# A change to a kernel

A Trainium2 kernel in raw Bass. Each change is traced through the code before it is run; then its result is given, and at the end why.

## The inputs

From the reference program:

~~~python
kernel_name = 'mk_macaron_d1_jaxref_r8_a003cd'
_drawn_inputs = setup_inputs
def setup_inputs(seed: int=0):
    np.random.seed(seed)
    _w = jnp.asarray
    def _L0_attn_setup():
        import jax, jax.numpy as jnp
        import numpy as np
        B, T = (4, 256)
        D_MODEL = 128
        N_HEADS = 8
        HEAD_DIM = 32
        KV_LRANK = 64
        def _orthogonalize_per_head(w):
            chunks = w.reshape(N_HEADS, HEAD_DIM, D_MODEL)
            def ns(m):
                A = m @ m.T
                Bm = 1.5 * jnp.eye(HEAD_DIM, dtype=m.dtype) - 0.5 * A
                return Bm @ m
            return jax.vmap(ns)(chunks).reshape(w.shape)
        key = jax.random.key(seed)
        ks = jax.random.split(key, 6)
        def lin(k, out_dim, in_dim):
            bound = 1.0 / np.sqrt(in_dim)
            return jax.random.uniform(k, (out_dim, in_dim), jnp.float32, -bound, bound)
        Wq = _orthogonalize_per_head(lin(ks[0], N_HEADS * HEAD_DIM, D_MODEL))
        return {'x': jax.random.normal(ks[1], (B, T, D_MODEL), jnp.float32), 'Wq': Wq, 'Wkv_down': lin(ks[2], KV_LRANK, D_MODEL), 'Wk_up': lin(ks[3], N_HEADS * HEAD_DIM, KV_LRANK), 'Wv_up': lin(ks[4], N_HEADS * HEAD_DIM, KV_LRANK), 'Wo': lin(ks[5], D_MODEL, N_HEADS * HEAD_DIM)}
    _L0_attn_in = _L0_attn_setup()
    def _L0_ffn_setup():
        import jax, jax.numpy as jnp
        import numpy as np
        B, S, D, H, O, E, K = (4, 256, 128, 256, 128, 8, 2)
        key = jax.random.key(seed)
        ks = jax.random.split(key, 8)
        x = jax.random.normal(ks[0], (B, S, D), dtype=jnp.float32)
        gate_w = jax.random.uniform(ks[1], (E, D), dtype=jnp.float32, minval=-1, maxval=1) * np.sqrt(6.0 / D)
        gate_b = jnp.zeros((E,), dtype=jnp.float32)
        w1 = jax.random.uniform(ks[2], (E, D, H), dtype=jnp.float32, minval=-1, maxval=1) * np.sqrt(6.0 / D)
        b1 = jnp.zeros((E, H), dtype=jnp.float32)
        w2 = jax.random.uniform(ks[3], (E, H, O), dtype=jnp.float32, minval=-1, maxval=1) * np.sqrt(6.0 / H)
        b2 = jnp.zeros((E, O), dtype=jnp.float32)
        return {'x': x, 'gate_w': gate_w, 'gate_b': gate_b, 'w1': w1, 'b1': b1, 'w2': w2, 'b2': b2}
    _L0_ffn_in = _L0_ffn_setup()
    _d = {'L0_attn_x': _L0_attn_in['x'], 'L0_attn_Wq': _L0_attn_in['Wq'], 'L0_attn_Wkv_down': _L0_attn_in['Wkv_down'], 'L0_attn_Wk_up': _L0_attn_in['Wk_up'], 'L0_attn_Wv_up': _L0_attn_in['Wv_up'], 'L0_attn_Wo': _L0_attn_in['Wo'], 'L0_ffn_gate_w': _L0_ffn_in['gate_w'], 'L0_ffn_gate_b': _L0_ffn_in['gate_b'], 'L0_ffn_w1': _L0_ffn_in['w1'], 'L0_ffn_b1': _L0_ffn_in['b1'], 'L0_ffn_w2': _L0_ffn_in['w2'], 'L0_ffn_b2': _L0_ffn_in['b2']}
    _x0 = _d['L0_attn_x']
    _d['L0_attn_x'] = jax.random.normal(jax.random.fold_in(jax.random.key(seed), 1), (16, 512, 128), dtype=_x0.dtype)
    del _x0
    return _d
def setup_inputs(seed=0):
    import zlib
    import numpy as np
    out = dict(_drawn_inputs(seed))
    spreads = {'L0_ffn_gate_b': (0.0, 0.1), 'L0_ffn_b1': (0.0, 0.1), 'L0_ffn_b2': (0.0, 0.1)}
    factors = {'L0_attn_Wq': 4.04, 'L0_attn_Wk_up': 3.886}
    for name, (base, spread) in spreads.items():
        noise = np.random.default_rng([zlib.crc32(name.encode()), seed]).standard_normal(out[name].shape)
        drawn = base * np.exp(spread * noise) if base else spread * noise
        out[name] = jnp.asarray(drawn.astype(out[name].dtype))
    for name, factor in factors.items():
        out[name] = (out[name] * factor).astype(out[name].dtype)
    return out
~~~

## The kernel

This version passes the check below.

~~~python
from contextlib import ExitStack
import concourse.bass as bass
from concourse import mybir
from concourse.alu_op_type import AluOpType as ALU
F32 = mybir.dt.float32
F32R = mybir.dt.float32r
I32 = mybir.dt.int32
ACT = mybir.ActivationFunctionType
AX = mybir.AxisListType
P = 128
EPS = 1e-5
RSQRT_MAGIC = 0x5F3759DF
NEWTON_STEPS = 3
EXPERTS, UNITS = 8, 16
TILES, HEADS, GROUP = 4, 8, 4
GROUPS = HEADS // GROUP
LAG = 3
def turn_steps(t, batches):
    slots = [[] for _ in range(2 * UNITS)]
    def put(slot, stage, batch, name, k=0):
        if 0 <= batch < batches:
            slots[slot].append((stage, batch, name, k))
    for half, stage, b in ((0, "A", t), (UNITS, "C", t - 2)):
        for u in range(UNITS):
            if u % 2 == 0 and u // 2 + 1 < EXPERTS:
                put(half + u, stage, b, "gb", u // 2 + 1)
            put(half + u, stage, b, "h", u)
            if u >= LAG:
                put(half + u, stage, b, "y", u - LAG)
    for half, stage, b in ((UNITS, "A", t), (0, "C", t - 3)):
        for i in range(LAG):
            put(half + i, stage, b, "y", UNITS - LAG + i)
        put(half + LAG - 1, stage, b, "fix")
        put(half + 5, stage, b, "back")
    put(6, "C", t - 3, "store")
    put(UNITS + 5, "A", t + 1, "load")
    b = t - 1
    for n in range(2):
        put(2 + n, "B", b, "v", n)
    for n in range(HEADS * TILES):
        put(n // 2, "B", b, "max", n)
    put(10, "B", b, "mrow", 0)
    put(UNITS + 2, "B", b, "mrow", 1)
    for n in range(HEADS * TILES):
        put(UNITS + n // 2, "B", b, "s", n)
    late = [(3, "pv", 0), (5, "pv", 1), (7, "pv", 2), (9, "pv", 3), (12, "sum", 0), (13, "pv", 4), (14, "pv", 5),
            (15, "pv", 6), (17, "pv", 7), (21, "sum", 1), (23, "wo", 0), (24, "back", 0)]
    for g, start in enumerate((5, 15)):
        for kt in range(1, TILES):
            late += [(start + 2 * (kt - 1) + j // 2, "add", (g * TILES + kt) * GROUP + j) for j in range(GROUP)]
    for at, name, k in late:
        if at < UNITS:
            put(UNITS + at, "B", b, name, k)
        else:
            put(at - UNITS, "B", b - 1, name, k)
    for at, stage, b in ((8, "C", t - 2), (UNITS + 8, "A", t + 1)):
        put(at, stage, b, "norm")
        put(at + 2, stage, b, "xT")
        put(at + 4, stage, b, "logits")
        put(at + 6, stage, b, "gT")
        put(at + 7, stage, b, "gb", 0)
    put(UNITS + 6, "B", t, "norm")
    put(UNITS + 8, "B", t, "xT")
    for g, at in enumerate((9, 13)):
        put(UNITS + at, "B", t, "q", g)
        put(UNITS + at + 1, "B", t, "k", g)
    return [step for slot in slots for step in slot]
def start_steps():
    return [("A", 0, n, 0) for n in ("load", "norm", "xT", "logits", "gT", "gb")]
ADDS = {
    "d_full": {"xT": 1, "logits": 2, "gT": 1, "h": 1, "back": 1, "q": 1, "k": 1, "max": 1, "mrow": 1, "sum": 1},
    "a_full": {"gb": 1, "v": 1, "s": 1, "wo": 1},
    "xn_done": {"norm": 1},
    "lg_done": {"logits": 1},
    "ex_done": {"logits": 1},
    "g_done": {"logits": 1},
    "hh_done": {"h": 1},
    "hl_done": {"h": 1},
    "y_used": {"y": 1},
    "y_full": {"fix": 1},
    "yT_done": {"fix": 1},
    "q_stacked": {"q": 16 * 3 * GROUP},
    "k_stacked": {"k": 16 * 3 * GROUP},
    "m_stacked": {"mrow": 32},
    "p_used": {"pv": 1},
    "p_added": {"add": 1},
    "o_read": {"sum": 1},
    "o_done": {"sum": 1},
    "x_in": {"load": 16},
    "x_out": {"store": 16},
}
ADDS["d_done"] = ADDS["d_full"]
ADDS["a_done"] = ADDS["a_full"]
def macaron_kernel(nc, x, wq, wkv_down, wk_up, wv_up, wo, gate_w, gate_b, w1, b1, w2, b2, out):
    BATCHES, TOKENS, D = x.shape
    HID = w1.shape[2]
    RANK = wkv_down.shape[0]
    HD = wq.shape[0]
    DH = HD // HEADS
    SCALE = float(DH) ** -0.5
    assert D == P and TOKENS == TILES * P and HID == 2 * P and HD == GROUPS * P and w1.shape[0] == EXPERTS
    STACK = 3 * DH
    KROWS = STACK + 2
    GROWS = 72
    D_RING, A_RING, X_RING = 3, 3, 4
    H_RING, GB_RING, P_RING = 4, 4, TILES
    FIRST_LOOPED, LAST_LOOPED = 3, BATCHES - 2
    LOOPS = LAST_LOOPED - FIRST_LOOPED + 1
    turns = [turn_steps(t, BATCHES) for t in range(BATCHES + 3)]
    before = start_steps() + [st for t in range(FIRST_LOOPED) for st in turns[t]]
    body = turns[FIRST_LOOPED]
    after = [st for t in range(LAST_LOOPED + 1, BATCHES + 3) for st in turns[t]]
    per_body = {sem: sum(adds.get(st[2], 0) for st in body) for sem, adds in ADDS.items()}
    assert per_body["d_full"] % D_RING == 0 and per_body["a_full"] % A_RING == 0
    counts = {}
    for sem, adds in ADDS.items():
        n = 0
        for st in start_steps() + [st for steps in turns for st in steps]:
            n += adds.get(st[2], 0)
            if st[2] in adds:
                counts[sem, st] = n
    with ExitStack() as ctx:
        def sb(name, shape, dt=F32):
            return ctx.enter_context(nc.sbuf_tensor(name, shape, dt))
        def sem(name):
            return ctx.enter_context(nc.semaphore(name))
        X = sb("X", [P, X_RING, TILES, D])
        w1h, w1l = sb("w1h", [P, EXPERTS * HID], F32R), sb("w1l", [P, EXPERTS * HID], F32R)
        w2h, w2l = sb("w2h", [P, UNITS, D], F32R), sb("w2l", [P, UNITS, D], F32R)
        wqkv_h, wqkv_l = sb("wqkv_h", [P, 3, HD], F32R), sb("wqkv_l", [P, 3, HD], F32R)
        wo_h, wo_l = sb("wo_h", [P, GROUPS, D], F32R), sb("wo_l", [P, GROUPS, D], F32R)
        gw_h, gw_l = sb("gw_h", [P, EXPERTS], F32R), sb("gw_l", [P, EXPERTS], F32R)
        neg_b1 = sb("neg_b1", [P, UNITS])
        b1_masked = sb("b1_masked", [P, UNITS, EXPERTS])
        gate_bias = sb("gate_bias", [P, TILES, EXPERTS])
        first_wins = sb("first_wins", [P, TILES, EXPERTS])
        b2_sb = sb("b2_sb", [EXPERTS, D])
        corr_f = sb("corr_f", [EXPERTS, D])
        corr = sb("corr", [GROWS, D], F32R)
        pick = sb("pick", [GROWS, EXPERTS, P], F32R)
        ident = sb("ident", [P, P])
        ones = sb("ones", [P, DH])
        stats, mv = sb("stats", [P, TILES, 6]), sb("mv", [P, TILES, 2])
        veps, rstd, nt = sb("veps", [P, TILES]), sb("rstd", [P, TILES]), sb("nt", [P, TILES])
        half_bits = sb("half_bits", [P, TILES], I32)
        xn = {s: sb("xn" + s, [P, TILES, D]) for s in "ABC"}
        xT_h = {s: sb("xT_h" + s, [P, TOKENS], F32R) for s in "ABC"}
        xT_l = {s: sb("xT_l" + s, [P, TOKENS], F32R) for s in "ABC"}
        lg, ex, pr = (sb(n, [P, TILES, EXPERTS]) for n in ("lg", "ex", "pr"))
        eq, cand, one1, one2, pr2, G = (sb(n, [P, TILES, EXPERTS]) for n in ("eq", "cand", "one1", "one2", "pr2", "G"))
        mx, sm, rs, m1, s1, m2, s2 = (sb(n, [P, TILES]) for n in ("mx", "sm", "rs", "m1", "s1", "m2", "s2"))
        gT = {s: sb("gT" + s, [GROWS, TOKENS], F32R) for s in "AC"}
        gb = sb("gb", [P, GB_RING, TOKENS])
        hg = sb("hg", [P, H_RING, TOKENS])
        hh, hl = sb("hh", [P, H_RING, TOKENS], F32R), sb("hl", [P, H_RING, TOKENS], F32R)
        yT, yT_B = sb("yT", [P, TOKENS]), sb("yT_B", [P, TOKENS])
        nat_h, nat_l = sb("nat_h", [P, 2, TOKENS], F32R), sb("nat_l", [P, 2, TOKENS], F32R)
        qs, ks = sb("qs", [KROWS, HEADS, TOKENS], F32R), sb("ks", [KROWS, HEADS, TOKENS], F32R)
        V = sb("V", [P, TILES, HD])
        neg_m = sb("neg_m", [P, TILES, HEADS])
        mrow_h, mrow_l = sb("mrow_h", [GROUP, TOKENS], F32R), sb("mrow_l", [GROUP, TOKENS], F32R)
        probs = sb("probs", [P, P_RING, GROUP, TOKENS])
        rden, o_n = sb("rden", [P, TOKENS]), sb("o_n", [P, TOKENS])
        o_h, o_l = sb("o_h", [P, GROUPS, TOKENS], F32R), sb("o_l", [P, GROUPS, TOKENS], F32R)
        pick_f = hg[0:GROWS, 0:2, :].rearrange("p a n -> p (a n)").rearrange("p (e n) -> p e n", e=EXPERTS)
        up_T = hg[0:RANK, 2, :]
        w1_raw = probs[:, 0, :, :].rearrange("p a n -> p (a n)")
        w2_raw = probs[:, 1, :, :].rearrange("p a n -> p (a n)").rearrange("p (u d) -> p u d", u=UNITS)
        wq_raw = probs[:, 2, 0, 0:GROUPS * D].rearrange("p (g d) -> p g d", g=GROUPS)
        wo_raw = probs[:, 2, 0, 256:256 + HD]
        wk_raw = probs[:, 2, 1, 0:GROUPS * RANK].rearrange("p (g r) -> p g r", g=GROUPS)
        wv_raw = probs[:, 2, 1, 128:128 + GROUPS * RANK].rearrange("p (g r) -> p g r", g=GROUPS)
        down_raw = probs[0:RANK, 2, 1, 256:256 + D]
        gw_raw = probs[0:EXPERTS, 2, 2, 0:D]
        b1_raw = probs[0:UNITS, 2, 2, 128:128 + P]
        dve_ring = [ctx.enter_context(nc.psum_tensor(f"dve_ring{i}", [P, TOKENS], F32)) for i in range(D_RING)]
        act_ring = [ctx.enter_context(nc.psum_tensor(f"act_ring{i}", [P, TOKENS], F32)) for i in range(A_RING)]
        y_bank = ctx.enter_context(nc.psum_tensor("y_bank", [P, TOKENS], F32))
        o_bank = ctx.enter_context(nc.psum_tensor("o_bank", [P, TOKENS], F32))
        S = {name: sem(name) for name in ADDS}
        d_full, d_done, a_full, a_done = S["d_full"], S["d_done"], S["a_full"], S["a_done"]
        weights_in = sem("weights_in")
        consts_made = sem("consts_made")
        setup_pe = sem("setup_pe")
        setup_dve = sem("setup_dve")
        link = sem("link")
        pool_link = sem("pool_link")
        class At:
            def __init__(self, step, turn):
                self.stage, _, self.name, self.k = self.step = step
                self.turn = turn
                self.batch = step[1] if turn is None else turn + step[1]
            def count(self, name, step=None, k=None, back=0, batch=0, stage=None):
                def key(turn):
                    return (name, (stage or self.stage, self.step[1] + batch + turn, step or self.name,
                                   self.k if k is None else k))
                if self.turn is None:
                    return counts.get(key(0), 0) - back
                n = counts[key(0)] - back
                assert all(counts[key(i)] - back == n + i * per_body[name] for i in range(LOOPS)), (name, self.step)
                return n + self.turn * per_body[name]
            def bank(self, name, ring):
                return (counts[name, self.step] - ADDS[name][self.name]) % ring
        def wait(eng, semaphore, value):
            if isinstance(value, int) and value <= 0:
                return
            eng.wait_ge(semaphore, value)
        def walk(eng, does):
            for step in before:
                if step[2] in does:
                    does[step[2]](At(step, None))
            with eng.Fori(0, LOOPS) as turn:
                for step in body:
                    if step[2] in does:
                        does[step[2]](At(step, turn))
            for step in after:
                if step[2] in does:
                    does[step[2]](At(step, None))
        print("SBUF left", nc.sbuf_bytes_remaining)
        block = ctx.enter_context(nc.Block())
        @block.sync
        def _(sp):
            x_v = x.rearrange("b (p n) d -> b p n d", n=TILES)
            out_v = out.rearrange("b (p n) d -> b p n d", n=TILES)
            for dst, src in (
                (wq_raw, wq.rearrange("(g p) d -> p g d", p=P)), (wo_raw, wo),
                (wk_raw, wk_up.rearrange("(g p) r -> p g r", p=P)),
                (wv_raw, wv_up.rearrange("(g p) r -> p g r", p=P)),
                (down_raw, wkv_down), (gw_raw, gate_w),
                (b1_raw, b1.rearrange("e (h p) -> (e h) p", p=P)),
                (w2_raw, w2.rearrange("e (h p) d -> p (e h) d", p=P)),
                (w1_raw.rearrange("p (e h) -> p e h", e=EXPERTS), w1.rearrange("e p h -> p e h")),
                (b2_sb[:], b2),
            ) + tuple((gate_bias[:, n, :], gate_b.partition_broadcast(P)) for n in range(TILES)):
                sp.dma_start(dst, src).then_inc(weights_in, 16)
            def load(at):
                wait(sp, S["x_in"], at.count("x_in", back=16))
                wait(sp, S["x_out"], at.count("x_out", "store", stage="C", batch=-X_RING))
                sp.dma_start(X[:, at.batch % X_RING, :, :], x_v[at.batch]).then_inc(S["x_in"], 16)
            def qk(at):
                sp.wait_ge(d_done, at.count("d_done"))
                wait(sp, a_full, at.count("a_full", "s", (at.k + 1) * GROUP * TILES - 1, batch=-1))
                kind, g = "qk".index(at.name), at.k
                stack = (qs, ks)[kind]
                halves = ((nat_h, nat_h, nat_l), (nat_h, nat_l, nat_h))[kind]
                for j in range(GROUP):
                    for r, half in enumerate(halves):
                        sp.dma_start(stack[r * DH:(r + 1) * DH, g * GROUP + j, :].bitcast(F32),
                                     half[j * DH:(j + 1) * DH, kind, :].bitcast(F32)).then_inc(S[at.name + "_stacked"], 16)
            def mrow(at):
                sp.wait_ge(d_done, at.count("d_done"))
                for r, row in enumerate((mrow_h, mrow_l)):
                    sp.dma_start(qs[STACK + r:STACK + r + 1, at.k * GROUP:(at.k + 1) * GROUP, :].rearrange("p h n -> p (h n)")
                                 .bitcast(F32), row[:].bitcast(F32)).then_inc(S["m_stacked"], 16)
            def store(at):
                sp.wait_ge(d_done, at.count("d_done", "back", 0))
                sp.dma_start(out_v[at.batch], X[:, at.batch % X_RING, :, :]).then_inc(S["x_out"], 16)
            walk(sp, {"load": load, "q": qk, "k": qk, "mrow": mrow, "store": store})
            sp.wait_ge(S["x_out"], 16 * BATCHES)
        WEIGHT_DMAS = 10 + TILES
        @block.gpsimd
        def _(pool):
            pool.memset(ident[:], 0.0).then_inc(pool_link, 1)
            pool.memset(pick_f, 0.0).then_inc(pool_link, 1)
            pool.memset(ones[:], 1.0)
            for e in range(EXPERTS):
                pool.memset(first_wins[:, :, e:e + 1], float(EXPERTS - e))
            pool.wait_ge(pool_link, 2)
            pool.affine_select(out=ident[:], in_=ident[:], compare_op=ALU.not_equal, fill=1.0, base=0,
                               pattern=[[-1, P]], channel_multiplier=1)
            pool.affine_select(out=pick_f, in_=pick_f, compare_op=ALU.not_equal, fill=1.0, base=0,
                               pattern=[[-1, EXPERTS], [0, P]], channel_multiplier=1).then_inc(pool_link, 1)
            pool.wait_ge(pool_link, 3)
            pool.affine_select(out=pick_f, in_=pick_f, compare_op=ALU.not_equal, fill=1.0, base=-64,
                               pattern=[[-1, EXPERTS], [0, P]], channel_multiplier=1).then_inc(consts_made, 1)
            def h(at):
                slot = at.k % H_RING
                pool.wait_ge(S["hh_done"], at.count("hh_done"))
                pool.tensor_tensor(hl[:, slot, :], hg[:, slot, :], hh[:, slot, :].bitcast(F32),
                                   ALU.subtract).then_inc(S["hl_done"], 1)
            def add(at):
                m, j = divmod(at.k, GROUP)
                kt = m % TILES
                pool.wait_ge(S["p_used"], at.count("p_used", "pv", m))
                if kt > 1:
                    pool.wait_ge(S["p_added"], at.count("p_added", "add", at.k - GROUP))
                pool.tensor_tensor(probs[:, kt, j, :], probs[:, kt - 1, j, :], probs[:, kt, j, :],
                                   ALU.add).then_inc(S["p_added"], 1)
            walk(pool, {"h": h, "add": add})
        @block.scalar
        def _(act):
            def logits(at):
                act.wait_ge(S["lg_done"], at.count("lg_done"))
                act.activation(ex[:], lg[:], ACT.Exp).then_inc(S["ex_done"], 1)
            def gb_(at):
                act.wait_ge(a_full, at.count("a_full"))
                act.activation(gb[:, at.k % GB_RING, :], act_ring[at.bank("a_full", A_RING)][:],
                               ACT.Copy).then_inc(a_done, 1)
            def h(at):
                slot = at.k % H_RING
                act.wait_ge(d_done, at.count("d_done"))
                wait(act, S["y_used"], at.count("y_used", "y", at.k, back=H_RING))
                act.activation(hh[:, slot, :], hg[:, slot, :], ACT.Copy).then_inc(S["hh_done"], 1)
            def fix(at):
                act.wait_ge(S["y_full"], at.count("y_full"))
                act.activation(yT[:], y_bank[:], ACT.Copy).then_inc(S["yT_done"], 1)
            def v(at):
                act.wait_ge(a_full, at.count("a_full"))
                act.activation(V[:, 2 * at.k:2 * at.k + 2, :].rearrange("p n d -> p (n d)"),
                               act_ring[at.bank("a_full", A_RING)][:], ACT.Copy).then_inc(a_done, 1)
            def s_(at):
                m, j = divmod(at.k, GROUP)
                g, kt = divmod(m, TILES)
                act.wait_ge(a_full, at.count("a_full"))
                if j == 0:
                    last_group = {"k": GROUPS - 1, "batch": -1} if g == 0 else {"k": g - 1}
                    if kt < TILES - 1:
                        last_group["k"] = (last_group["k"] * TILES + kt + 2) * GROUP - 1
                        wait(act, S["p_added"], at.count("p_added", "add", **last_group))
                    else:
                        wait(act, d_full, at.count("d_full", "sum", **last_group))
                act.activation(probs[:, m % P_RING, j, :], act_ring[at.bank("a_full", A_RING)][:],
                               ACT.Exp, scale=SCALE).then_inc(a_done, 1)
            def wo_(at):
                act.wait_ge(a_full, at.count("a_full"))
                act.activation(yT_B[:], act_ring[at.bank("a_full", A_RING)][:], ACT.Copy).then_inc(a_done, 1)
            act.wait_ge(weights_in, 16 * WEIGHT_DMAS)
            walk(act, {"logits": logits, "gb": gb_, "h": h, "fix": fix, "v": v, "s": s_, "wo": wo_})
        @block.vector
        def _(dve):
            V_ = nc.vector
            steps_linked = {"norm": 5 + 3 * NEWTON_STEPS, "logits": 16, "gT": 1, "xT": 1, "mrow": 1, "sum": 1, "q": 1, "k": 1}
            per_turn = sum(steps_linked.get(st[2], 0) for st in body)
            linked = {"n": 0, "turn": None}
            def chain(ins):
                linked["n"] += 1
                ins.then_inc(link, 1)
                n, turn = linked["n"], linked["turn"]
                dve.wait_ge(link, n if turn is None else n + turn * per_turn)
            def split_done(hi, lo, src):
                chain(V_.tensor_copy(hi, src))
                return V_.tensor_tensor(lo, src, hi.bitcast(F32), ALU.subtract)
            V_.memset(corr[:].bitcast(F32), 0.0)
            for s in "AC":
                V_.memset(gT[s][:].bitcast(F32), 0.0)
            V_.memset(b1_masked[:], 0.0)
            V_.memset(ks[STACK:KROWS, :, :].bitcast(F32), 1.0)
            dve.wait_ge(weights_in, 16 * WEIGHT_DMAS)
            split_done(w1h[:], w1l[:], w1_raw)
            split_done(w2h[:], w2l[:], w2_raw)
            dve.wait_ge(consts_made, 1)
            V_.tensor_copy(pick[:], pick_f)
            dve.wait_ge(setup_pe, 1)
            split_done(wqkv_h[:, 0, :], wqkv_l[:, 0, :], dve_ring[0][:, 0:HD])
            split_done(wo_h[:].rearrange("p g d -> p (g d)"), wo_l[:].rearrange("p g d -> p (g d)"),
                       dve_ring[0][:, HD:HD + GROUPS * D])
            V_.tensor_copy(up_T, dve_ring[1][0:RANK, :])
            split_done(gw_h[:], gw_l[:], dve_ring[2][:, 0:EXPERTS])
            for e in range(EXPERTS):
                V_.tensor_copy(b1_masked[:, 2 * e:2 * e + 2, e], dve_ring[2][:, EXPERTS + 2 * e:EXPERTS + 2 * e + 2])
            V_.tensor_scalar(neg_b1[:], dve_ring[2][:, EXPERTS:EXPERTS + UNITS], -1.0, None,
                             ALU.mult).then_inc(setup_dve, 1)
            dve.wait_ge(setup_pe, 2)
            split_done(wqkv_h[:, 1:3, :].rearrange("p a n -> p (a n)"),
                       wqkv_l[:, 1:3, :].rearrange("p a n -> p (a n)"), act_ring[0][:])
            chain(V_.tensor_tensor(corr_f[:], act_ring[1][0:EXPERTS, 0:D], b2_sb[:], ALU.add))
            chain(V_.tensor_copy(corr[0:EXPERTS, :], corr_f[:]))
            V_.tensor_copy(corr[64:64 + EXPERTS, :], corr[0:EXPERTS, :])
            V_.tensor_tensor(corr[32:32 + EXPERTS, :], corr_f[:], corr[0:EXPERTS, :].bitcast(F32),
                             ALU.subtract).then_inc(setup_dve, 1)
            def norm(at):
                xb = X[:, at.batch % X_RING, :, :]
                if at.stage == "A":
                    dve.wait_ge(S["x_in"], at.batch * 16 + 16)
                else:
                    dve.wait_ge(d_done, at.count("d_done", "back", stage="AB"["BC".index(at.stage)]))
                for n in range(TILES):
                    last = V_.bn_stats(out=stats[:, n, :], in_=xb[:, n, :])
                chain(last)
                V_.memset(nt[:, 0:1], 0.0)
                for n in range(TILES):
                    last = V_.bn_aggr(mv[:, n, :], stats[:, n, :])
                chain(last)
                chain(V_.tensor_scalar(veps[:], mv[:, :, 1], EPS, None, ALU.add))
                chain(V_.tensor_scalar(half_bits[:], veps[:].bitcast(I32), 1, None, ALU.logical_shift_right))
                last = V_.tensor_scalar(rstd[:].bitcast(I32), half_bits[:], -1.0, float(RSQRT_MAGIC), ALU.mult, ALU.add)
                for _ in range(NEWTON_STEPS):
                    chain(last)
                    chain(V_.tensor_tensor(nt[:], rstd[:], rstd[:], ALU.mult))
                    chain(V_.scalar_tensor_tensor(out=nt[:], in0=nt[:], scalar=-0.5, in1=veps[:], op0=ALU.mult, op1=ALU.mult))
                    last = V_.scalar_tensor_tensor(out=rstd[:], in0=nt[:], scalar=1.5, in1=rstd[:], op0=ALU.add, op1=ALU.mult)
                chain(last)
                for n in range(TILES):
                    last = V_.tensor_scalar(xn[at.stage][:, n, :], xb[:, n, :], mv[:, n, 0:1], rstd[:, n:n + 1],
                                            ALU.subtract, ALU.mult)
                last.then_inc(S["xn_done"], 1)
            def ring(at):
                dve.wait_ge(d_full, at.count("d_full"))
                return dve_ring[at.bank("d_full", D_RING)]
            def xT(at):
                split_done(xT_h[at.stage][:], xT_l[at.stage][:], ring(at)[:]).then_inc(d_done, 1)
            def wide(small):
                return small.unsqueeze(2).to_broadcast([P, TILES, EXPERTS])
            def logits(at):
                bank = ring(at)
                V_.tensor_tensor(lg[:], bank[:, 0:TILES * EXPERTS].rearrange("p (n e) -> p n e", n=TILES),
                                 gate_bias[:], ALU.add).then_inc(d_done, 2)
                dve.wait_ge(d_done, at.count("d_done"))
                chain(V_.tensor_reduce(mx[:], lg[:], AX.X, ALU.max))
                V_.tensor_tensor(lg[:], lg[:], wide(mx[:]), ALU.subtract).then_inc(S["lg_done"], 1)
                dve.wait_ge(S["ex_done"], at.count("ex_done"))
                chain(V_.tensor_reduce(sm[:], ex[:], AX.X, ALU.add))
                chain(V_.reciprocal(rs[:], sm[:]))
                chain(V_.tensor_tensor(pr[:], ex[:], wide(rs[:]), ALU.mult))
                chain(V_.tensor_reduce(m1[:], pr[:], AX.X, ALU.max))
                chain(V_.tensor_tensor(eq[:], pr[:], wide(m1[:]), ALU.is_equal))
                chain(V_.tensor_tensor(cand[:], eq[:], first_wins[:], ALU.mult))
                chain(V_.tensor_reduce(s1[:], cand[:], AX.X, ALU.max))
                chain(V_.tensor_tensor(one1[:], cand[:], wide(s1[:]), ALU.is_equal))
                chain(V_.scalar_tensor_tensor(out=pr2[:], in0=one1[:], scalar=-2.0, in1=pr[:], op0=ALU.mult, op1=ALU.add))
                chain(V_.tensor_reduce(m2[:], pr2[:], AX.X, ALU.max))
                chain(V_.tensor_tensor(eq[:], pr2[:], wide(m2[:]), ALU.is_equal))
                chain(V_.tensor_tensor(cand[:], eq[:], first_wins[:], ALU.mult))
                chain(V_.tensor_reduce(s2[:], cand[:], AX.X, ALU.max))
                chain(V_.tensor_tensor(one2[:], cand[:], wide(s2[:]), ALU.is_equal))
                chain(V_.tensor_tensor(one2[:], one2[:], one1[:], ALU.add))
                V_.scalar_tensor_tensor(out=G[:], in0=pr[:], scalar=0.5, in1=one2[:], op0=ALU.mult,
                                        op1=ALU.mult).then_inc(S["g_done"], 1)
            def gT_(at):
                bank = ring(at)
                rows = gT[at.stage]
                chain(V_.tensor_copy(rows[0:EXPERTS, :], bank[0:EXPERTS, :]))
                V_.tensor_copy(rows[32:32 + EXPERTS, :], rows[0:EXPERTS, :])
                V_.tensor_tensor(rows[64:64 + EXPERTS, :], bank[0:EXPERTS, :], rows[0:EXPERTS, :].bitcast(F32),
                                 ALU.subtract).then_inc(d_done, 1)
            def h(at):
                wait(dve, S["hl_done"], at.count("hl_done", back=H_RING))
                if at.k % 2 == 0:
                    dve.wait_ge(a_done, at.count("a_done", "gb", at.k // 2))
                V_.scalar_tensor_tensor(out=hg[:, at.k % H_RING, :], in0=ring(at)[:], scalar=neg_b1[:, at.k:at.k + 1],
                                        in1=gb[:, (at.k // 2) % GB_RING, :], op0=ALU.max, op1=ALU.mult).then_inc(d_done, 1)
            def back(at):
                xb = X[:, at.batch % X_RING, :, :].rearrange("p n d -> p (n d)")
                V_.tensor_tensor(xb, ring(at)[:], xb, ALU.add).then_inc(d_done, 1)
            def qk(at):
                slot, stacked = "qk".index(at.name), at.name + "_stacked"
                wait(dve, S[stacked], at.count(stacked, back=ADDS[stacked][at.name]))
                split_done(nat_h[:, slot, :], nat_l[:, slot, :], ring(at)[:]).then_inc(d_done, 1)
            def max_(at):
                head, n = divmod(at.k, TILES)
                V_.tensor_reduce(neg_m[:, n, head:head + 1], ring(at)[:], AX.X, ALU.max, negate=True).then_inc(d_done, 1)
            def mrow(at):
                bank = ring(at)
                wait(dve, S["m_stacked"], at.count("m_stacked", back=32))
                split_done(mrow_h[:], mrow_l[:], bank[0:GROUP, :]).then_inc(d_done, 1)
            def sum_(at):
                g = at.k
                V_.reciprocal(rden[:], ring(at)[:]).then_inc(d_done, 1)
                dve.wait_ge(d_done, at.count("d_done"))
                V_.tensor_tensor(o_n[:], o_bank[:], rden[:], ALU.mult).then_inc(S["o_read"], 1)
                dve.wait_ge(S["o_read"], at.count("o_read", "sum", g))
                chain(V_.tensor_copy(o_h[:, g, :], o_n[:]))
                V_.tensor_tensor(o_l[:, g, :], o_n[:], o_h[:, g, :].bitcast(F32), ALU.subtract).then_inc(S["o_done"], 1)
            does = {"norm": norm, "xT": xT, "logits": logits, "gT": gT_, "h": h, "back": back, "q": qk, "k": qk,
                    "max": max_, "mrow": mrow, "sum": sum_}
            for step in before:
                if step[2] in does:
                    does[step[2]](At(step, None))
            with dve.Fori(0, LOOPS) as turn:
                linked["turn"], start = turn, linked["n"]
                for step in body:
                    if step[2] in does:
                        does[step[2]](At(step, turn))
                assert linked["n"] - start == per_turn
            linked["n"] += (LOOPS - 1) * per_turn
            linked["turn"] = None
            for step in after:
                if step[2] in does:
                    does[step[2]](At(step, None))
        @block.tensor
        def _(pe):
            def product3(dst, wh, wl, mh, ml, start=True, stop=True):
                pe_mm(dst, wh, mh, start=start, stop=False)
                pe_mm(dst, wl, mh, start=False, stop=False)
                return pe_mm(dst, wh, ml, start=False, stop=stop)
            def pe_mm(dst, w, m, start=True, stop=True):
                return nc.tensor.matmul(dst, w, m, start=start, stop=stop)
            pe.wait_ge(weights_in, 16 * WEIGHT_DMAS)
            pe.wait_ge(consts_made, 1)
            for g in range(GROUPS):
                nc.tensor.transpose(dve_ring[0][:, g * P:(g + 1) * P], wq_raw[:, g, :], ident[:])
                nc.tensor.transpose(dve_ring[0][:, HD + g * D:HD + (g + 1) * D], wo_raw[:, g * P:(g + 1) * P], ident[:])
                nc.tensor.transpose(dve_ring[1][0:RANK, g * P:(g + 1) * P], wk_raw[:, g, :], ident[:])
                nc.tensor.transpose(dve_ring[1][0:RANK, HD + g * P:HD + (g + 1) * P], wv_raw[:, g, :], ident[:])
            nc.tensor.transpose(dve_ring[2][:, 0:EXPERTS], gw_raw, ident[0:EXPERTS, 0:EXPERTS])
            nc.tensor.transpose(dve_ring[2][:, EXPERTS:EXPERTS + UNITS], b1_raw,
                                ident[0:UNITS, 0:UNITS]).then_inc(setup_pe, 1)
            pe.wait_ge(setup_dve, 1)
            pe_mm(act_ring[0][:], down_raw, up_T)
            for u in range(UNITS):
                last = pe_mm(act_ring[1][0:EXPERTS, 0:D], b1_masked[:, u, :], w2_raw[:, u, :],
                             start=(u == 0), stop=(u == UNITS - 1))
            last.then_inc(setup_pe, 1)
            pe.wait_ge(setup_dve, 2)
            def ring_d(at):
                wait(pe, d_done, at.count("d_done", back=D_RING + ADDS["d_full"][at.name] - 1))
                return dve_ring[at.bank("d_full", D_RING)]
            def ring_a(at):
                wait(pe, a_done, at.count("a_done", back=A_RING))
                return act_ring[at.bank("a_full", A_RING)]
            def tokens(n):
                return slice(n * P, (n + 1) * P)
            def xT(at):
                bank = ring_d(at)
                pe.wait_ge(S["xn_done"], at.count("xn_done", "norm", 0))
                for n in range(TILES):
                    last = nc.tensor.transpose(bank[:, tokens(n)], xn[at.stage][:, n, :], ident[:])
                last.then_inc(d_full, 1)
            def logits(at):
                bank = ring_d(at)
                pe.wait_ge(d_done, at.count("d_done", "xT", 0))
                for n in range(TILES):
                    last = product3(bank[:, n * EXPERTS:(n + 1) * EXPERTS], xT_h[at.stage][:, tokens(n)], xT_l[at.stage][:, tokens(n)],
                                    gw_h[:], gw_l[:])
                last.then_inc(d_full, 2)
            def gT_(at):
                bank = ring_d(at)
                pe.wait_ge(S["g_done"], at.count("g_done", "logits", 0))
                for n in range(TILES):
                    last = nc.tensor.transpose(bank[0:EXPERTS, tokens(n)], G[:, n, :], ident[:])
                last.then_inc(d_full, 1)
            def gb_(at):
                bank = ring_a(at)
                if at.k == 0:
                    pe.wait_ge(d_done, at.count("d_done", "gT", 0))
                pe_mm(bank[:], pick[:, at.k, :], gT[at.stage][:]).then_inc(a_full, 1)
            def h(at):
                product3(ring_d(at)[:], w1h[:, at.k * P:(at.k + 1) * P], w1l[:, at.k * P:(at.k + 1) * P],
                         xT_h[at.stage][:], xT_l[at.stage][:]).then_inc(d_full, 1)
            def y(at):
                slot = at.k % H_RING
                pe.wait_ge(S["hl_done"], at.count("hl_done", "h"))
                if at.k == 0:
                    wait(pe, S["yT_done"], at.count("yT_done", "fix", 0, back=1))
                product3(y_bank[:], w2h[:, at.k, :], w2l[:, at.k, :], hh[:, slot, :], hl[:, slot, :],
                         start=at.k == 0, stop=False).then_inc(S["y_used"], 1)
            def fix(at):
                pe_mm(y_bank[:], corr[:], gT[at.stage][:], start=False, stop=True).then_inc(S["y_full"], 1)
            def back(at):
                bank = ring_d(at)
                if at.stage == "B":
                    pe.wait_ge(a_done, at.count("a_done", "wo", 0))
                else:
                    pe.wait_ge(S["yT_done"], at.count("yT_done", "fix", 0))
                for n in range(TILES):
                    last = nc.tensor.transpose(bank[:, tokens(n)], (yT_B if at.stage == "B" else yT)[:, tokens(n)], ident[:])
                last.then_inc(d_full, 1)
            def qk(at):
                bank, kind, g = ring_d(at), "qk".index(at.name), at.k
                if at.k == 0:
                    pe.wait_ge(d_done, at.count("d_done", "xT", 0))
                product3(bank[:], wqkv_h[:, kind, g * P:(g + 1) * P], wqkv_l[:, kind, g * P:(g + 1) * P],
                         xT_h[at.stage][:], xT_l[at.stage][:]).then_inc(d_full, 1)
            def v(at):
                bank = ring_a(at)
                for i in range(2):
                    n = 2 * at.k + i
                    last = product3(bank[:, i * HD:(i + 1) * HD], xT_h[at.stage][:, tokens(n)], xT_l[at.stage][:, tokens(n)],
                                    wqkv_h[:, 2, :], wqkv_l[:, 2, :])
                last.then_inc(a_full, 1)
            def max_(at):
                head, n = divmod(at.k, TILES)
                bank = ring_d(at)
                if at.k % (GROUP * TILES) == 0:
                    pe.wait_ge(S["q_stacked"], at.count("q_stacked", "q", head // GROUP))
                    pe.wait_ge(S["k_stacked"], at.count("k_stacked", "k", head // GROUP))
                pe_mm(bank[:], qs[0:STACK, head, tokens(n)], ks[0:STACK, head, :]).then_inc(d_full, 1)
            def mrow(at):
                bank = ring_d(at)
                pe.wait_ge(d_done, at.count("d_done", "max", (at.k + 1) * GROUP * TILES - 1))
                for n in range(TILES):
                    last = nc.tensor.transpose(bank[0:GROUP, tokens(n)], neg_m[:, n, at.k * GROUP:(at.k + 1) * GROUP],
                                               ident[:])
                last.then_inc(d_full, 1)
            def s_(at):
                m, j = divmod(at.k, GROUP)
                g, kt = divmod(m, TILES)
                bank = ring_a(at)
                if kt == 0 and j == 0:
                    pe.wait_ge(S["m_stacked"], at.count("m_stacked", "mrow", g))
                head = g * GROUP + j
                pe_mm(bank[:], ks[:, head, tokens(kt)], qs[:, head, :]).then_inc(a_full, 1)
            def pv(at):
                g, kt = divmod(at.k, TILES)
                pe.wait_ge(a_done, at.count("a_done", "s", at.k * GROUP + GROUP - 1))
                if kt == 0:
                    wait(pe, S["o_read"], at.count("o_read", "sum", g, back=1))
                for j in range(GROUP):
                    head = g * GROUP + j
                    last = nc.tensor.matmul(o_bank[j * DH:(j + 1) * DH, :], V[:, kt, head * DH:(head + 1) * DH],
                                            probs[:, at.k % P_RING, j, :], start=kt == 0, stop=kt == TILES - 1)
                last.then_inc(S["p_used"], 1)
            def sum_(at):
                bank = ring_d(at)
                pe.wait_ge(S["p_added"], at.count("p_added", "add", (at.k + 1) * TILES * GROUP - 1))
                for j in range(GROUP):
                    last = nc.tensor.matmul(bank[j * DH:(j + 1) * DH, :], ones[:], probs[:, TILES - 1, j, :], start=True, stop=True)
                last.then_inc(d_full, 1)
            def wo_(at):
                bank = ring_a(at)
                pe.wait_ge(S["o_done"], at.count("o_done", "sum", GROUPS - 1))
                for g in range(GROUPS):
                    last = product3(bank[:], wo_h[:, g, :], wo_l[:, g, :], o_h[:, g, :], o_l[:, g, :],
                                    start=g == 0, stop=g == GROUPS - 1)
                last.then_inc(a_full, 1)
            walk(pe, {"xT": xT, "logits": logits, "gT": gT_, "gb": gb_, "h": h, "y": y, "fix": fix, "back": back,
                      "q": qk, "k": qk, "v": v, "max": max_, "mrow": mrow, "s": s_, "pv": pv, "sum": sum_, "wo": wo_})
_INS = ['L0_attn_x', 'L0_attn_Wq', 'L0_attn_Wkv_down', 'L0_attn_Wk_up', 'L0_attn_Wv_up', 'L0_attn_Wo',
        'L0_ffn_gate_w', 'L0_ffn_gate_b', 'L0_ffn_w1', 'L0_ffn_b1', 'L0_ffn_w2', 'L0_ffn_b2']
def kernel(**inputs):
    import numpy as _np
    import concourse.bacc as _bacc
    from concourse import mybir as _mybir
    from concourse.bass_utils import run_bass_kernel_spmd as _run
    nc = _bacc.Bacc("TRN2", target_bir_lowering=False, num_devices=1)
    arrays, args = {}, []
    for name in _INS:
        a = _np.ascontiguousarray(inputs[name])
        arrays[f"in_{name}_dram"] = a
        args.append(nc.dram_tensor(f"in_{name}_dram", a.shape, _mybir.dt.from_np(a.dtype), kind="ExternalInput").ap())
    shape = inputs['L0_attn_x'].shape
    args.append(nc.dram_tensor("out_0_dram", shape, _mybir.dt.float32, kind="ExternalOutput").ap())
    macaron_kernel(nc, *args)
    r = _run(nc, [arrays], core_ids=[0])
    return r.results[0]["out_0_dram"]
~~~

## The check

Each version is built for the chip and then run in the instruction-level simulator with its race detector on. The run must end, and the outputs must be finite and agree with the reference within bounds. A version can fail by a data race, a semaphore race, a deadlock, NaN or inf, wrong values, a read of memory that it has not written, or a refusal by the build. The simulator fills memory that was never written with NaN and refuses most reads of bytes that still belong to an earlier tile.

## Change 1, to the kernel above

~~~diff
--- before.py
+++ after.py
@@ -201,6 +201,8 @@
                 return n + self.turn * per_body[name]
             def bank(self, name, ring):
                 return (counts[name, self.step] - ADDS[name][self.name]) % ring
+        def x_place(eng, at):
+            return at.batch % X_RING if at.turn is None else eng.snap(at.batch % X_RING)
         def wait(eng, semaphore, value):
             if isinstance(value, int) and value <= 0:
                 return
@@ -216,7 +218,6 @@
             for step in after:
                 if step[2] in does:
                     does[step[2]](At(step, None))
-        print("SBUF left", nc.sbuf_bytes_remaining)
         block = ctx.enter_context(nc.Block())
         @block.sync
         def _(sp):
@@ -234,12 +235,13 @@
             ) + tuple((gate_bias[:, n, :], gate_b.partition_broadcast(P)) for n in range(TILES)):
                 sp.dma_start(dst, src).then_inc(weights_in, 16)
             def load(at):
-                wait(sp, S["x_in"], at.count("x_in", back=16))
+                place = x_place(sp, at)
+                if at.turn is None:
+                    wait(sp, S["xn_done"], at.count("xn_done", "norm", batch=-1))
                 wait(sp, S["x_out"], at.count("x_out", "store", stage="C", batch=-X_RING))
-                sp.dma_start(X[:, at.batch % X_RING, :, :], x_v[at.batch]).then_inc(S["x_in"], 16)
+                sp.dma_start(X[:, place, :, :], x_v[at.batch]).then_inc(S["x_in"], 16)
             def qk(at):
                 sp.wait_ge(d_done, at.count("d_done"))
-                wait(sp, a_full, at.count("a_full", "s", (at.k + 1) * GROUP * TILES - 1, batch=-1))
                 kind, g = "qk".index(at.name), at.k
                 stack = (qs, ks)[kind]
                 halves = ((nat_h, nat_h, nat_l), (nat_h, nat_l, nat_h))[kind]
@@ -253,8 +255,9 @@
                     sp.dma_start(qs[STACK + r:STACK + r + 1, at.k * GROUP:(at.k + 1) * GROUP, :].rearrange("p h n -> p (h n)")
                                  .bitcast(F32), row[:].bitcast(F32)).then_inc(S["m_stacked"], 16)
             def store(at):
+                place = x_place(sp, at)
                 sp.wait_ge(d_done, at.count("d_done", "back", 0))
-                sp.dma_start(out_v[at.batch], X[:, at.batch % X_RING, :, :]).then_inc(S["x_out"], 16)
+                sp.dma_start(out_v[at.batch], X[:, place, :, :]).then_inc(S["x_out"], 16)
             walk(sp, {"load": load, "q": qk, "k": qk, "mrow": mrow, "store": store})
             sp.wait_ge(S["x_out"], 16 * BATCHES)
         WEIGHT_DMAS = 10 + TILES
@@ -369,11 +372,12 @@
             V_.tensor_tensor(corr[32:32 + EXPERTS, :], corr_f[:], corr[0:EXPERTS, :].bitcast(F32),
                              ALU.subtract).then_inc(setup_dve, 1)
             def norm(at):
-                xb = X[:, at.batch % X_RING, :, :]
+                xb = X[:, x_place(dve, at), :, :]
                 if at.stage == "A":
                     dve.wait_ge(S["x_in"], at.batch * 16 + 16)
                 else:
                     dve.wait_ge(d_done, at.count("d_done", "back", stage="AB"["BC".index(at.stage)]))
+                V_.memset(nt[:, 0:1], 0.0)
                 for n in range(TILES):
                     last = V_.bn_stats(out=stats[:, n, :], in_=xb[:, n, :])
                 chain(last)
@@ -440,7 +444,7 @@
                 V_.scalar_tensor_tensor(out=hg[:, at.k % H_RING, :], in0=ring(at)[:], scalar=neg_b1[:, at.k:at.k + 1],
                                         in1=gb[:, (at.k // 2) % GB_RING, :], op0=ALU.max, op1=ALU.mult).then_inc(d_done, 1)
             def back(at):
-                xb = X[:, at.batch % X_RING, :, :].rearrange("p n d -> p (n d)")
+                xb = X[:, x_place(dve, at), :, :].rearrange("p n d -> p (n d)")
                 V_.tensor_tensor(xb, ring(at)[:], xb, ALU.add).then_inc(d_done, 1)
             def qk(at):
                 slot, stacked = "qk".index(at.name), at.name + "_stacked"
~~~

### Trace

1. The hunks in diff order.
 - A helper `x_place` is added. It returns a Python number outside the loop and `eng.snap(at.batch % X_RING)` inside it.
 - The `print` of free SBUF goes.
 - SP `load`: the wait on `x_in` (back=16) goes. A wait on `xn_done` for the previous batch's norm is added, only when `at.turn is None`. X is indexed by `place`.
 - SP `qk`: the wait on `a_full` for step "s", k `(at.k + 1) * GROUP * TILES - 1`, batch -1, goes. The DMAs write `qs` and `ks`.
 - SP `store`: X is indexed by `place`.
 - DVE `norm`: X is indexed by the snapped place, and `V_.memset(nt[:, 0:1], 0.0)` is added before `bn_stats`.
 - DVE `back`: X is indexed by the snapped place.

2. `x_place`. With `turn` from 0 to 11 and step[1] equal to, say, 4 for the load, the place runs 0, 1, 2, 3, 0 and so on, the same value as the old expression. Each call is traced inside the body on the engine that uses it (`sp` in load and store, `dve` in norm and back), so it is recomputed each trip. There are two snaps on SP and six on DVE (norm A, B, C and back A, B, C). The place stays in 0..3. No address changes.

3. `load`, outside the loop. Load of batch 0 looks up norm of batch -1, gets 0, and skips the wait. Load 1, in turn 0 at slot 21, waits for norm (A,0), which comes from `start_steps`. Load 2, in turn 1, waits for norm (A,1), which sits at slot 24 of turn 0. All are earlier in every engine's order, so nothing waits on itself. DVE passes `dve.wait_ge(S["x_in"], at.batch * 16 + 16)` before that norm, so the earlier load has landed.

4. `load`, inside the loop. Question: can load t and load t+1 be in flight together on `x_in`, so that DVE's wait is met by mixed increments? Load t is issued in turn t-1 at slot 21. Later in that turn, at slot 25, SP runs "q" with `sp.wait_ge(d_done, at.count("d_done"))`. DVE produces that count after norm (A,t) at slot 24 of the same turn, and norm (A,t) waited for `x_in` of batch t. So SP cannot reach load t+1 until load t has landed. The seam at turn 2 to turn 3 has the same slots (load 3, then q(B,2)). The last loaded batch, 15, is in turn 14, inside the loop, and `after` holds no load. The suspicion closes on the q wait.

5. Slot reuse in X. Load t+1 overwrites place (t+1)%4, last held by batch t-3. `wait(sp, S["x_out"], ... batch=-X_RING)` is kept. The store of t-3 is at slot 6 of turn t, ahead of slot 21. This is closed.

6. The added memset. Its neighbours on DVE are the previous norm's reader of `nt` and the next writer. Every read of `nt` in the Newton steps is by an instruction followed by `chain(last)`, which waits on `link`, so the old reads have completed. The new write is followed by the chained `bn_stats`, then the old memset writes the same 0.0, and further chained steps come before `nt[:]` is fully written by the square. The value is overwritten unread. It is legal: fp32, SBUF, [128,1]. It is harmless.

7. SP `qk`, the removed wait. The DMAs write `stack[r * DH:(r + 1) * DH, g * GROUP + j, :]`: for g=0 heads 0..3, for g=1 heads 4..7, rows 0..95. There is one `qs` and one `ks`, with no batch ring. The readers of the previous batch's contents are PE "max" and "s": `pe_mm(bank[:], ks[:, head, tokens(kt)], qs[:, head, :])`. The question is what orders those reads before the DMA now.

8. Slots in turn t. `put(UNITS + n // 2, "B", b, "s", n)` with b=t-1 puts n=0..15 (heads 0..3) at slots 16..23 and n=16..31 (heads 4..7) at slots 24..31. The steps of batch t are at `(9, 13)`: q0 at 25, k0 at 26, q1 at 29, k1 at 30. "max" for b=t-1 is at slots 0..15.

9. Group 0: the last s of heads 0..3 is n=15 at slot 23, before PE's q0 at slot 25. The Trainium skill's PSUM and TensorE pages state that matmuls start and complete in program order. SP waits for `d_done` of q0, which DVE posts after `d_full` of PE's q0, which follows s(15). So the group 0 overwrite stays ordered. For "max", the same chain covers both groups.

10. Group 1, traced at turn 1, the first turn with a previous batch. Slot 29 gets s(26), s(27) for batch 0 and then q1 for batch 1 on PE. Slot 30 holds s(28), s(29), and slot 31 holds s(30), s(31). These are m=7, g=1, kt=3, heads 4, 5, 6, 7, reading `qs[:, 4..7, :]` in full. PE's q1 comes before all four.

11. SP's q1 now waits only for `d_done` of q1. DVE reaches it after `ring(at)` sees `d_full` for q1 and after `q_stacked` minus 192, which is q0's twelve DMAs. Neither depends on s(28)..s(31). Then SP starts twelve DMAs into `qs[0:96, 4..7, :]`. PE meanwhile must pass `a_done` back 3 before each s, and those depend on ACT, which must run its Exps and in turn wait for `p_added` or `d_full` of "sum". PE may therefore still be before s(28) when the DMAs write. Nothing orders the two.

12. The removed call had k=(1+1)*16-1=31, batch -1: exactly s(31) of the previous batch. For k1 at slot 30, s(28) and s(29) precede it on PE if put earlier in the slot, but s(30) and s(31) at slot 31 follow and read `ks[:, 6..7, tokens(3)]` in rows 0..95, which k1's DMAs overwrite. The same gap remains.

13. Checking for another ordering on SP: its steps before q1 are the store at slot 6 (from turn 3 on), mrow 0 at slot 10, mrow 1 at slot 18, load at 21, q0 at 25 and k0 at 26. None waits on `a_full` or on anything later than PE's k0. On DVE, the h and back steps before q1 use `d_full`, `a_done` for gb, and `hl_done`, and the norm steps wait on `x_in` or `d_done`. The `a_done` for gb is at most the one at slot 28 or earlier, so it precedes s(28) in the ring too. The gap stays open in turn 1 and in all later turns through 15.

14. mrow: its DMAs write rows 96 and 97 of `qs` at slots 10 and 18, before the new batch's s steps of the same heads and after the old ones on PE. This is untouched. No wait was added that could close a cycle.

15. Weighing: the snaps, load ordering and memset hold. The one fault is the unordered pair of q1/k1 DMA writes into `qs`/`ks` heads 4..7 and PE's reads in s(28)..s(31) (k1 against s(30), s(31)). Wrong values may follow if the DMA wins, but the missing order exists on every schedule and is expected to be reported first, at batch 1's q1 in turn 1. The forecast is a data race.

Verdict before the run: it fails with a data race (chance of passing: 4 in 100).

### Result

The version failed with a data race.

~~~text
RaceCondition: Single-core race (core 0)
WRITE(qs) without proper synchronization with prior op READ(qs) which is PE instruction #435, but this WRITE is only synchronized with PE instructions through #434. The current op is SDMA packets on HWDGE queue of SP (qSPDynamicHW) engines 0,1,2,3,4,5,6,7,8,9,10,11,12,13,14,15 (#92 on engine 0).
Prior Instruction I-6037 :  PE Matmult wait:S[a_done]>=44 out=[dt.float32@act_ring1_set:[[512, 128], [1, 512]]] in=[dt.float32r@qs_set+2048:[[4096, 98], [1, 512]], dt.float32r@ks_set+2432:[[4096, 98], [1, 128]]] start_tensor_calc=True stop_tensor_calc=True tile_size=(128, 128) tile_position=(0, 0)  update:S[a_full]++1
Current Instruction I-156 :  SP DMACopy wait:S[d_done]>=89 out=[dt.float32@qs_set+2048:[[4096, 32], [1, 512]]] in=[dt.float32@nat_h_set:[[1024, 32], [1, 512]]] queue=qSPDynamicHW mode=Copy oob_is_err=True cce_op=AluOpType.bypass single_packet=False ant_dge_precooked=False  update:S[q_stacked]+=16
~~~

## Trying a fix

Step 11 found it: the write is batch 1's q1 into `qs_set+2048`, head 4, behind only `d_done` 89; PE #435 is s(28), with `ks_set+2432` = 2048 + 384, head 4, `tokens(3)`. The dropped `a_full` wait alone covered s(28) to s(31).

~~~diff
--- before.py
+++ after.py
@@ -243,4 +243,5 @@
             def qk(at):
                 sp.wait_ge(d_done, at.count("d_done"))
+                wait(sp, a_full, at.count("a_full", "s", (at.k + 1) * GROUP * TILES - 1, batch=-1))
                 kind, g = "qk".index(at.name), at.k
                 stack = (qs, ks)[kind]
~~~

The wait counts s(15) for group 0 and s(31) for group 1 of the previous batch, so q and k copies both follow the last reads of their heads. s(31) needs nothing from the new batch's stacked q1 or k1, so no cycle appears. Loads stay separated by q0's `d_done`, which follows the norm that consumed `x_in`. The remaining risk is a hidden fault in the snapped places or in the thinner load waits after turn 1; both trace clean. Chance of passing: 93 in 100.

The patched version passed the check.

The run confirms that the restored wait closes the race and that neither the snapped places nor the thinner `load` waits hid a second fault in the simulator; the patched version was not run on a chip. It cures the fault. The try places the thinner `load` waits after turn 1, but load 3 in turn 2 still waits on `xn_done`, and only the loads inside the loop, from turn 3 on, go without it. The patch gives up one part of the change, the deleted `qk` wait. For group 0 that wait orders nothing new, as step 9 shows, so guarding it with `at.k == 1` is another possible patch, though no run tested it.

## Why change 1 failed

The rule comes from the code: a DMA may overwrite bytes that an engine other than its issuer reads only after a semaphore that follows the last of those reads. Before the change, the `a_full` wait in SP's `qk` gave group 1 that order, because the Trainium skill's TensorE page has matmuls finish in program order. The skill's overview calls unsynced access a real hazard, so a chip is exposed too. Corruption there depends on timing and is not run.

The trace in hindsight. Steps 10 and 11 decided it, and both hold. The k1 against s(30), s(31) part of step 12 follows from the code but is not shown by the message, which stops at the first pair. The patched version covers that pair as well, since the same wait stands before the k1 DMAs. It also keeps the snaps, the `load` waits and the added memset of steps 2 to 6, so in the simulator those doubts are settled.

To carry over. When a wait is dropped before a DMA that refills a buffer, list every instruction, on any engine, that reads the old contents, and check that what the remaining waits count follows the last of those reads. For matmuls, compare their place in PE order with the matmul behind the remaining wait.
